# A change to a kernel

A Trainium2 kernel in raw Bass. Each change is traced through the code before it is run; then its result is given, and at the end why.

## The inputs

The reference program's inputs, by name, type and shape:

~~~text
x: float32 [6250, 256]
src: int32 [106250]
dst: int32 [106250]
edge_weight: float32 [106250]
L0_gnn_weight: float32 [256, 256]
L0_gnn_bias: float32 [256]
L1_gnn_W: float32 [256, 256]
L1_gnn_b: float32 [256]
L1_gnn_mag_w: float32 [1, 256]
L1_gnn_mag_b: float32 [1]
L1_gnn_attn_w: float32 [1, 512]
L2_gnn_W: float32 [256, 256]
L2_gnn_a: float32 [1, 512]
L3_gnn_w_neigh: float32 [256, 256]
L3_gnn_w_self: float32 [256, 256]
L3_gnn_b_self: float32 [256]
~~~

## The kernel

This version passes the check below. Parts that the changes do not touch are left out, as marked.

~~~python
from contextlib import ExitStack
import concourse.bass as bass
from concourse import mybir
P = 128
F32 = mybir.dt.float32
BF16 = mybir.dt.bfloat16
I32 = mybir.dt.int32
ALU = mybir.AluOpType
ACT = mybir.ActivationFunctionType
AX = mybir.AxisListType
N, D, E = 6250, 256, 106250
NB = -(-N // P)
TAIL = N - (NB - 1) * P
ET = -(-E // P)
EC = -(-ET // P)
W = D + 3
AUX, AUX2, AUX3 = D, D + 1, D + 2
RING = 16
HALF = RING // 2
S_REAL = ET + NB - 1
ITERS = -(-S_REAL // RING)
S = ITERS * RING
assert S - S_REAL <= 1
SH = S // 2
UN = 7
assert ITERS % 2 == 1
assert NB % UN == 0 and SH <= 512 and TAIL > 96
OUTER = NB // UN
ACC_BANKS = 4
SLOTS = 40
GR = 20
NG = S // GR
TURNS = S // SLOTS
BATCH = 5
HOTS = 10
CMP = 10
SUBS = GR // BATCH
OWN = 4
BIG = 2e30
LATE = 17
HALVES = ((0, 28), (28, NB))
BY_DVE = 5
FINISH = {(4, 6): (0, 1), (5, 3): (2,), (5, 6): (3,), (6, 3): (4,), (6, 6): (5, 6)}
SQ_ACT = 37
CW = S + 4
assert S % SLOTS == 0 and SLOTS == 2 * GR
GR0 = 16
NG0 = S // GR0
SLOTS0 = 3 * GR0
B0 = GR0 // 2
HOTS0 = 8
X2_ACT = 3 * UN
LAND = 4
# ... lines 54 to 59 stand in the diff
def gnn_program(nc, x, src, dst, edge_weight, w0, bias0, w1, b1, mag_w, mag_b, attn_w, w2, a2,
                w_neigh, w_self, b_self, out):
    with ExitStack() as ctx:
        def sb(name, shape, dt=F32):
            return ctx.enter_context(nc.sbuf_tensor(name, shape, dt))
        sems = {}
        def sem(name):
            if name not in sems:
                sems[name] = ctx.enter_context(nc.semaphore(name))
            return sems[name]
        X = sb("X", [P, NB, D])
        H = sb("H", [P, NB, W])
        A = sb("A", [P, NB, W])
        G = sb("G", [P, RING, W])
        onehot = sb("onehot", [P, RING, P])
        plain = sb("plain", [P, RING, P], BF16)
        src_tab = sb("src_tab", [P, S], I32)
        dst_tab = sb("dst_tab", [P, S])
        w_tab = sb("w_tab", [P, S])
        misc = sb("misc", [P, S])
        block_tab = misc[64:65, 0:S].bitcast(I32)
        same_tab = sb("same_tab", [P, S])
        bias_s = misc[32:33, 0:D]
        ones_row = misc[32:33, D:D + P]
        iota_b = sb("iota_b", [P, P], BF16)
        iota_node = sb("iota_node", [P, P])
        iota_part = sb("iota_part", [P, 1])
        ident = sb("ident", [P, P])
        wT = {n: sb(n, [P, 2, w]) for n, w in (("w0T", D + 1), ("w1T", W), ("w2T", D + 2), ("wnT", D), ("wsT", D))}
        zero_col = sb("zero_col", [P, 1])
        wide_rows = sb("wide_rows", [P, 4, D])
        wide = {n: wide_rows[:, j, :] for j, n in enumerate(("mag", "at_s", "at_t", "bb"))}
        wide["a_src"], wide["a_dst"] = wide["mag"], wide["at_s"]
        mag_b_col = sb("mag_b_col", [P, 1])
        bias_1 = wide_rows[:, 0:2, :].rearrange("p j d -> p (j d)")[:, 0:W]
        u_parts = wide["bb"].bitcast(BF16)
        vT = onehot[:, :, :].rearrange("p k e -> p (k e)")[:, 0:UN * D].rearrange("p (k d) -> p k d", k=UN)
        junk = G[:, 0:UN, 0:D]
        square_out = plain[:, 0:8, :].bitcast(F32).rearrange("p k e -> p (k e)").rearrange("p (k d) -> p k d", k=2)
        stats = G[:, UN:, :].rearrange("p k w -> p (k w)")[:, 0:NB * 6].rearrange("p (b c) -> p b c", b=NB)
        mv = sb("mv", [P, NB, 2])
        cut = mv[:, :, :].rearrange("p b c -> p (b c)")[0:GR, 0:(P + 2) // 2].bitcast(BF16)[:, 0:P + 1]
        cols = sb("cols", [P, 36, NB])
        ecols = sb("ecols", [P, 18, RING])
        coef = sb("coef", [P, 2, GR0])
        x_flat = X[:, :, :].rearrange("p b d -> p (b d)")
        ring0 = x_flat[:, 0:SLOTS0 * W].rearrange("p (k w) -> p k w", k=SLOTS0)
        ident_b = sb("ident_b", [P, P], BF16)
        tiny = sb("tiny", [P, 8])
        table = nc.dram_tensor("table", [NB * P, W], F32, kind="Internal").ap()
        rows_dram = nc.dram_tensor("rows_dram", [S, P], BF16, kind="Internal").ap()
        cuts_dram = nc.dram_tensor("cuts_dram", [S, P + 1], BF16, kind="Internal").ap()
        links_dram = nc.dram_tensor("links_dram", [3, CW], BF16, kind="Internal").ap()
        own_dram = nc.dram_tensor("own_dram", [P, S], F32, kind="Internal").ap()
        x_dram = nc.dram_tensor("x_dram", [NB * P, D], F32, kind="Internal").ap()
        psum = ctx.enter_context(nc.psum_tensor("psum", [P, 8, 512], F32))
        iota_psum = psum[:, 6, P:2 * P]
        turned = [psum[:, k, 0:D] for k in range(4)]
# ... lines 118 to 124 stand in the diff
            return cols[:, ncol[name], :]
        def colb(name, b):
            c = col(name)
            return c[:, bass.ds(b, 1)]
        a_flat = A[:, :, :].rearrange("p b w -> p (b w)")
        h_flat = H[:, :, :].rearrange("p b w -> p (b w)")
        ring = x_flat[:, 0:SLOTS * W].rearrange("p (k w) -> p k w", k=SLOTS)
        run_max = x_flat[0:GR, SLOTS * W:SLOTS * W + P]
        back_max = x_flat[0:GR, SLOTS * W + P:SLOTS * W + 2 * P]
        assert SLOTS * W + 2 * P <= NB * D
        g_flat = G[:, :, :].rearrange("p k w -> p (k w)")
        oht = g_flat[:, 0:2 * B0 * P].rearrange("p (m k e) -> p m k e", m=2, k=B0)
        o = 2 * B0 * P
        hot_n = g_flat[:, o:o + B0 * P].bitcast(BF16).rearrange("p (m k e) -> p m k e", m=2, k=B0)
        o += B0 * P
        JW = D + GR0 // 2
        junk0 = g_flat[:, o:o + 4 * JW].rearrange("p (q m e) -> p q m e", q=2, m=2)
        assert o + 4 * JW <= RING * W
        hots0 = onehot[:, 0:HOTS0, :]
        equal0 = onehot[:, HOTS0:RING, :].rearrange("p k e -> p (k e)").bitcast(BF16).rearrange("p (k e) -> p k e", k=GR0)
        rows0 = plain[:, :, :].rearrange("p (m k) e -> p m k e", m=2)
        x_again = [g_flat[:, m * UN * D:(m + 1) * UN * D].rearrange("p (k d) -> p k d", k=UN) for m in range(2)]
        RSW = NG * (P + 1)
        cuts = g_flat[0:GR, 0:RSW // 2].bitcast(BF16).rearrange("p (g e) -> p g e", g=NG)
        equal = g_flat[:, RSW // 2:RSW // 2 + GR * P // 2].bitcast(BF16).rearrange("p (k e) -> p k e", k=GR)
        assert RSW % 2 == 0 and RSW // 2 + GR * P // 2 <= RING * W
        hots = onehot[:, 0:HOTS, :]
        spare = onehot[:, HOTS:, :].rearrange("p k e -> p (k e)")
        plain_flat = plain[:, :, :].rearrange("p k e -> p (k e)")
        dst_rows = plain_flat[:, 0:2 * BATCH * P].rearrange("p (m k e) -> p m k e", m=2, k=BATCH)
        hot_t = spare[:, 0:BATCH * P].bitcast(BF16).rearrange("p (m k e) -> p m k e", m=2, k=BATCH)
        no_link = plain_flat[0:1, 0:CW]
        no_pass = plain_flat[0:1, CW:2 * CW]
        no_back = spare[0:1, 0:CW // 2].bitcast(BF16)
        ones0 = spare[0:1, 5 * P:6 * P]
        late_v = spare[:, 0:D]
        assert 2 * CW <= RING * P and CW // 2 <= 5 * P
        not_own = w_tab[:, :]
        e_flat = ecols[:, :, :].rearrange("p a b -> p (a b)")
        e_names = ("dot0", "dot1", "om", "d2", "den", "inv", "sn2", "sn", "clip", "r", "scale", "ln_p", "ln_m", "log")
        def en(name):
            return e_flat[:, e_names.index(name) * GR0:(e_names.index(name) + 1) * GR0]
        zg = [e_flat[:, 0:GR], e_flat[:, GR:2 * GR]]
        cg = [e_flat[:, 2 * GR:3 * GR], e_flat[:, 3 * GR:4 * GR]]
        tg = e_flat[:, 4 * GR:5 * GR]
        cand = e_flat[:, 5 * GR:6 * GR]
        ends_at = e_flat[0:1, 6 * GR:8 * GR + 2]
        run_row, back_row = ends_at[:, 0:GR + 1], ends_at[:, GR + 1:2 * GR + 2]
# ... lines 173 to 231 left out
        def half(name, h):
            return col(name)[:, HALVES[h][0]:HALVES[h][1]]
        def part_of(t, c):
            return t[:, c * UN:c * UN + UN]
        def sweep(eng, chain, step, then=None):
# ... lines 237 to 265 left out
        def _(sp):
# ... lines 267 to 285 left out
            sp.dma_start(wide["bb"], bias0.rearrange("(p d) -> p d", p=1).to_broadcast([P, D])).then_inc(sem("weights_in"), 16)
            for name, row in (("at_s", attn_w[:, 0:D]), ("at_t", attn_w[:, D:2 * D])):
                sp.dma_start(wide[name], row.to_broadcast([P, D])).then_inc(sem("vectors_in"), 16)
            with nc.allow_non_contiguous_dma(reason="a column"):
                sp.dma_start(wT["w1T"][:, :, AUX:AUX + 1], mag_w.rearrange("o (c p) -> p c o", p=P)).then_inc(sem("vectors_in"), 16)
# ... lines 291 to 344 left out
            for name, row in (("a_src", a2[:, 0:D]), ("a_dst", a2[:, D:2 * D])):
                sp.dma_start(wide[name], row.to_broadcast([P, D])).then_inc(sem("vectors_in"), 16)
# ... lines 347 to 379 left out
        def _(pool):
# ... lines 381 to 402 left out
            pool.memset(A[:, :, :], 0.0).then_inc(sem("sums_zero"), 1)
# ... lines 404 to 409 left out
        def _(pe):
# ... lines 411 to 437 left out
            def turn(n, source, b):
                j = n * NB + b
                if n == 0:
                    pe.wait_ge(sem("mixed"), NB + b + 1)
# ... lines 442 to 588 left out
            transform(0, A, wT["w0T"], D + 1)
# ... lines 590 to 594 left out
            transform(3, A, wT["wnT"], D)
        @block.scalar
        def _(act):
            chain = Chain(act, "act_step")
            def func(out_, in_, f, **kw):
                kw.setdefault("bias", zero_col[:, 0:1])
                return act.activation(out_, in_, f, **kw)
# ... lines 602 to 610 left out
            def weigh0(s):
# ... lines 612 to 614 left out
                func(hots0[:, s % HOTS0, :], equal0[:, s % GR0, :], ACT.Identity,
                     scale=coef[:, s // GR0 % 2, s % GR0:s % GR0 + 1]).then_inc(sem("hot_w"), 1)
# ... lines 617 to 625 left out
            def edge_logs(g):
                act.wait_ge(sem("sn_clipped"), g + 1)
                func(en("ln_p"), en("clip"), ACT.Ln, bias=tiny[:, 1:2])
                func(en("ln_m"), en("clip"), ACT.Ln, bias=tiny[:, 1:2], scale=-1.0).then_inc(sem("logs"), 1)
# ... lines 630 to 650 left out
            def weigh(q, i, t):
# ... lines 652 to 654 left out
                func(hots[:, t % HOTS, :], equal[:, t % GR, :], ACT.Identity,
                     scale=cg[t // GR][:, t % GR:t % GR + 1]).then_inc(sem("hot_w"), 1)
# ... lines 657 to 682 left out
            def norm_first(b):
                func(H[:, b, 0:D], X[:, b, :], ACT.Relu, bias=col("nmr")[:, b:b + 1],
                     scale=col("rstd")[:, b:b + 1]).then_inc(sem("normed_first"), 1)
# ... lines 686 to 693 left out
            def norm_block(n, b):
                if b % UN == 0:
                    act.wait_ge(sem("rstd_part"), (n - 1) * OUTER + b // UN + 1)
                func(H[:, b, 0:D], X[:, b, :], ACT.Relu, bias=col("nmr")[:, b:b + 1],
                     scale=col("rstd")[:, b:b + 1]).then_inc(sem("normed"), 1)
# ... lines 699 to 702 left out
            def norm_and_turn(n, squares=False):
                if n > 1:
                    root_part(n, 0)
                for b in range(NB + 3):
# ... lines 707 to 710 left out
                    if squares and b > 2:
                        act.wait_ge(sem("product_kept"), n * NB + b + 2)
                        square_block(H[:, b - 3, 0:D], "mm", b - 3, 3 * NB + b - 3)
# ... lines 714 to 721 left out
                square_first(b)
            act.wait_ge(sem("rows_kept"), 1)
            for b in range(FREE, NB):
                norm_first(b)
            for b in range(UN, X2_ACT):
                square_first(b)
            def asked(n):
                act.wait_ge(sem("arg_ready"), n)
            asked(1)
            func(tiny[:, 3:4], tiny[:, 2:3], ACT.Sqrt).then_inc(sem("value_ready"), 1)
            asked(2)
            func(tiny[:, 4:5], tiny[:, 3:4], ACT.Tanh).then_inc(sem("value_ready"), 1)
            weighted_layer0()
            def roots(n, h, *pairs):
                asked(n)
                for out_, in_ in pairs:
                    ins = func(half(out_, h), half(in_, h), ACT.Sqrt)
                ins.then_inc(sem("value_ready"), 1)
            def logs(n, h):
                asked(n)
                func(half("ln_p", h), half("f1", h), ACT.Ln, bias=tiny[:, 1:2])
                func(half("ln_m", h), half("f1", h), ACT.Ln, bias=tiny[:, 1:2], scale=-1.0).then_inc(sem("value_ready"), 1)
            def tanhs(n, h, out_, in_):
                asked(n)
                func(half(out_, h), half(in_, h), ACT.Tanh).then_inc(sem("value_ready"), 1)
            for b in range(NB):
                act.wait_ge(sem("mixed"), b + 1)
                square_block(A[:, b, 0:D], "aa", b, b)
                if b == 28:
                    roots(3, 0, ("f0", "f0"))
                if b == 34:
                    tanhs(4, 0, "f0", "f0")
            roots(5, 1, ("f0", "f0"))
            for b in range(NB + 1):
                if b < NB:
                    act.wait_ge(sem("mixed"), NB + b + 1)
                    square_block(A[:, b, 0:D], "vv", b, NB + b)
                if b:
                    keep_turned(0, b - 1)
                if b == 4:
                    tanhs(6, 1, "f0", "f0")
                if b == 31:
                    roots(7, 0, ("f0", "f0"), ("f2", "f2"))
                if b == 35:
                    logs(8, 0)
                if b == 40:
                    tanhs(9, 0, "f3", "f3")
            roots(10, 1, ("f0", "f0"), ("f2", "f2"))
# ... lines 770 to 776 stand in the diff
                if b == 3:
                    logs(11, 1)
                if b == 8:
                    tanhs(12, 1, "f3", "f3")
                if b == 29:
                    roots(13, 0, ("f0", "f0"), ("f3", "rr"))
                if b == 33:
                    logs(14, 0)
                if b == 38:
                    tanhs(15, 0, "f1", "f0")
            roots(16, 1, ("f0", "f0"), ("f3", "rr"))
            logs(17, 1)
            root_part(1, 0)
            tanhs(18, 1, "f1", "f0")
            norm_and_turn(1, squares=True)
            asked(19)
            func(col("f0"), col("f0"), ACT.Sqrt)
            func(col("mag"), H[:, :, AUX], ACT.Sigmoid, bias=mag_b_col[:, 0:1]).then_inc(sem("value_ready"), 1)
            act.wait_ge(sem("scale_ready"), 1)
            for c in range(BY_DVE, OUTER):
                for b in part(c):
                    ins = func(H[:, b, 0:D], H[:, b, 0:D], ACT.Identity, scale=col("t1")[:, b:b + 1])
                ins.then_inc(sem("rows_scaled_act"), 1)
            weighted(0)
            for b in range(SQ_ACT):
                act.wait_ge(sem("combined"), b + 1)
                square_block(A[:, b, 0:D], "aa", b, 4 * NB + b)
            asked(20)
            chain(func(col("f0"), col("f0"), ACT.Sqrt))
            func(col("f1"), col("f0"), ACT.Tanh).then_inc(sem("value_ready"), 1)
            norm_and_turn(2)
            weighted(1)
            act.wait_ge(sem("weights_2"), 1)
            for b in range(NB + 1):
                if b < NB:
                    func(H[:, b, 0:D], A[:, b, 0:D], ACT.Relu, scale=col("t1")[:, b:b + 1]).then_inc(sem("elu_in"), 1)
                if b:
                    act.wait_ge(sem("elu_in"), b)
                    func(H[:, b - 1, 0:D], H[:, b - 1, 0:D], ACT.Exp, scale=-1.0).then_inc(sem("elu_exp"), 1)
            root_part(3, 0)
            for c in range(OUTER):
                if c + 1 < OUTER:
                    root_part(3, c + 1)
                for b in part(c):
                    norm_block(3, b)
            for b in range(NB):
                act.wait_ge(sem("late_turned"), b + 1)
                act.wait_ge(sem("late_product"), b)
# ... lines 825 to 828 left out
        def _(dve):
            chain = Chain(dve, "vec_step")
            ts, tt, stt = dve.tensor_scalar, dve.tensor_tensor, dve.scalar_tensor_tensor
# ... lines 832 to 868 left out
            for c in range(EC):
                ins = stt(pick[:, c, :], iota_s, t_end[:, c:c + 1], pick[:, c, :], ALU.is_le, ALU.mult)
# ... lines 871 to 880 left out
            tt(col("t0"), m0, m1, ALU.add)
            tt(col("t1"), v0, v1, ALU.add)
            chain(tt(col("t2"), m0, m1, ALU.subtract))
            ts(mv[:, :, 0], col("t0"), 0.5, None, ALU.mult)
            chain(stt(col("t2"), col("t2"), 0.25, col("t2"), ALU.mult, ALU.mult))
            stt(mv[:, :, 1], col("t1"), 1.0 / D, col("t2"), ALU.mult, ALU.add).then_inc(sem("var_ready"), 1)
            dve.wait_ge(sem("std_ready"), 1)
            chain(dve.reciprocal(col("rstd"), col("std")))
            stt(col("nmr"), mv[:, :, 0], -1.0, col("rstd"), ALU.mult, ALU.mult).then_inc(sem("rstd_ready"), 1)
            dve.wait_ge(sem("tables_summed"), 1)
            for h in range(2):
# ... lines 892 to 897 left out
                chain(stt(dst_tab[:, a:z], iota_s[:, a:z], -float(P), psum[:, h, 0:SH], ALU.mult, ALU.add))
# ... lines 899 to 940 left out
            def add_sum(q, i, t, at, same=None):
# ... lines 942 to 945 left out
                total = blk(A, at, 0, W)
                stt(total, total, same, psum[:, t % ACC_BANKS, 0:W], ALU.mult, ALU.add).then_inc(sem("sum_added"), 1)
            def equals(q, i, t):
                dve.wait_ge(sem("hot_w"), i * SLOTS + ((q + 1) * S + t + CMP))
                compare(equal[:, t % GR:t % GR + CMP, :], i * SLOTS + t, CMP, iota_psum).then_inc(sem("equal_in"), 1)
            def ring_in(q, i, h):
                for j in range(SUBS):
                    batch_in(dve, q, i, h % 2 * SUBS + j, h // 2)
            def guard(out_, in_, least=MIN_NORM ** 2):
                chain(ts(out_, in_, least, None, ALU.max))
            calls = [0]
            def scalar_func(ins):
                ins.then_inc(sem("arg_ready"), 1)
                calls[0] += 1
                dve.wait_ge(sem("value_ready"), calls[0])
            def ask(ins):
                ins.then_inc(sem("arg_ready"), 1)
                calls[0] += 1
            def answered():
                dve.wait_ge(sem("value_ready"), calls[0])
            def rows(source, k_scale, b):
                return ts(blk(source, b), blk(source, b), colb(k_scale, b), None, ALU.mult)
            dve.memset(H[:, :, AUX], -0.5)
            chain(dve.memset(H[:, :, AUX3], 0.0))
            dve.sem_inc(sem("aux_kept"), 1)
            for b in range(X2_ACT, NB):
                dve.wait_ge(sem("normed_first"), b + 1)
                if b >= X2_ACT + UN:
                    dve.wait_ge(sem("x2_dve"), b - X2_ACT - UN + 1)
                stt(junk[:, b % UN, :], H[:, b, 0:D], 1.0, H[:, b, 0:D], ALU.mult, ALU.mult,
                    accum_out=H[:, b, AUX2:AUX2 + 1]).then_inc(sem("x2_dve"), 1)
            dve.wait_ge(sem("x2_dve"), NB - X2_ACT)
            dve.wait_ge(sem("x2_act"), X2_ACT)
            chain(dve.tensor_copy(col("x2"), H[:, :, AUX2]))
            dve.wait_ge(sem("vectors_in"), 16 * 3)
            for j, name in ((AUX2, "at_s"), (AUX3, "at_t")):
                for c in range(2):
                    chain(stt(junk[:, c, :], wT["w1T"][:, c, 0:D], 1.0, wide[name], ALU.mult, ALU.mult,
                              accum_out=wT["w1T"][:, c, j:j + 1]))
                chain(stt(junk[:, 2, :], bias_1[:, 0:D], 1.0, wide[name], ALU.mult, ALU.mult,
                          accum_out=col("rho")[:, j - AUX2:j - AUX2 + 1]))
            dve.memset(bias_1[:, AUX:AUX + 1], 0.0)
            chain(dve.tensor_copy(bias_1[:, AUX2:W], col("rho")[:, 0:2]))
            chain(stt(junk[:, 0, :], wide["bb"], 1.0, wide["bb"], ALU.mult, ALU.mult, accum_out=tiny[:, 2:3]))
            scalar_func(ts(tiny[:, 2:3], tiny[:, 2:3], MIN_NORM ** 2, None, ALU.max))
            scalar_func(dve.reciprocal(tiny[:, 5:6], tiny[:, 3:4]))
            chain(tt(tiny[:, 5:6], tiny[:, 5:6], tiny[:, 4:5], ALU.mult))
            chain(ts(wide["bb"], wide["bb"], tiny[:, 5:6], None, ALU.mult))
            chain(stt(junk[:, 0, :], wide["bb"], 1.0, wide["bb"], ALU.mult, ALU.mult, accum_out=tiny[:, 6:7]))
            for c in range(2):
# ... lines 996 to 1001 stand in the diff
            ts(col("hl"), col("t1"), 0.5, None, ALU.mult)
            chain(dve.reciprocal(col("r"), col("t1")))
            chain(ts(col("r"), col("r"), 2.0, None, ALU.mult))
            dve.sem_inc(sem("rows0_free"), 1)
            dve.wait_ge(sem("table_stored"), 16 * OUTER)
            dve.tensor_copy(H[:, :, AUX], col("x2")).then_inc(sem("own_squares"), 1)
            def own_numbers(f):
                dve.wait_ge(sem(f"rows0_in{f % 2}"), 16 * (f // 2 + 1))
                if f >= 2:
                    dve.wait_ge(sem("hot_f"), f - 1)
                ts(hot_n[:, f % 2, :, :].rearrange("p k e -> p (k e)"), rows0[:, f % 2, :, :].rearrange("p k e -> p (k e)"),
                   iota_part[:, 0:1], None, ALU.is_equal).then_inc(sem("hot_n"), 1)
            def own_dot(s):
                k, q = s % GR0, s // GR0 % 2
                at = GR0 // 2 - 1 - k // 2
                dve.wait_ge(sem("own_row"), s + 1)
                if s % LAND == 0:
                    landed(dve, s)
                if s >= 2:
                    dve.wait_ge(sem("own_used"), s - 1)
                stt(junk0[:, q, k % 2, at:at + D + 1], psum[:, 4 + s % 4, 0:D + 1], 1.0, ring0[:, s % SLOTS0, 0:D + 1],
                    ALU.mult, ALU.mult, accum_out=en(f"dot{q}")[:, k:k + 1]).then_inc(sem("own_used"), 1)
            def equal_to(s):
                if s >= GR0:
                    dve.wait_ge(sem("hot_w"), GR + s - GR0 + 1)
                ts(equal0[:, s % GR0, :], iota_b[:, :], dst_tab[:, s:s + 1], None, ALU.is_equal).then_inc(sem("equal_0"), 1)
            def pairs(t):
                return t.rearrange("p (j m) -> p j m", m=2)
            def edge_distances(g):
                q, first = g % 2, g * GR0 % SLOTS0
                rows_ = ring0[:, first:first + GR0, :]
                y2 = rows_[:, :, AUX2]
                half = junk0[:, q, :, D:D + GR0 // 2][:, :, ::-1].rearrange("p m j -> p j m")
                dve.wait_ge(sem("own_used"), (g + 1) * GR0)
                ts(pairs(en("om")), half, 2.0, 1.0, ALU.mult, ALU.add)
                chain(stt(en("d2"), en(f"dot{q}"), -2.0, y2, ALU.mult, ALU.add))
                chain(tt(rows_[:, :, AUX3], en("d2"), en("om"), ALU.add))
                chain(tt(en("den"), en("om"), y2, ALU.mult))
                chain(tt(en("den"), rows_[:, :, AUX3], en("den"), ALU.subtract))
                chain(ts(en("inv"), en("den"), MIN_NORM, None, ALU.max))
                chain(dve.reciprocal(en("inv"), en("inv")))
                stt(en("d2"), en("d2"), 0.0, en("inv"), ALU.max, ALU.mult)
                chain(stt(en("den"), en("den"), 0.0, en("inv"), ALU.max, ALU.mult))
                chain(tt(en("den"), en("d2"), en("den"), ALU.mult))
                ts(en("sn2"), en("den"), MIN_NORM ** 2, None, ALU.max).then_inc(sem("sn2"), 1)
            def edge_scales(g):
                dve.wait_ge(sem("sn"), g + 1)
                ts(en("clip"), en("sn"), CLIP, None, ALU.min).then_inc(sem("sn_clipped"), 1)
                chain(dve.reciprocal(en("r"), en("sn")))
                chain(stt(en("r"), en("r"), 0.5, en("inv"), ALU.mult, ALU.mult))
                chain(tt(en("scale"), en("r"), w_tab[:, g * GR0:(g + 1) * GR0], ALU.mult))
            def edge_coefs(g):
                dve.wait_ge(sem("logs"), g + 1)
                chain(tt(en("log"), en("ln_p"), en("ln_m"), ALU.subtract))
                tt(coef[:, g % 2, :], en("log"), en("scale"), ALU.mult).then_inc(sem("coefs"), 1)
            dve.wait_ge(sem("sums_zero"), 1)
            for g in range(-3, NG0):
                if g >= 0:
                    at = blocks_at(mybir.EngineType.DVE, g * GR0, GR0)
                for k in range(GR0):
                    if g >= 0:
                        add_sum(-1, 0, g * GR0 + k, at[k])
                    if 0 <= g + 2 < NG0:
                        own_dot((g + 2) * GR0 + k)
                    if 0 <= g * GR0 + k + 12 < S:
                        equal_to(g * GR0 + k + 12)
                    if k == 0 and 0 <= g + 1 < NG0:
                        edge_distances(g + 1)
                    if k == 2 and g + 3 < NG0:
                        own_numbers(2 * (g + 3))
                    if k == 4 and 0 <= g + 1 < NG0:
                        edge_scales(g + 1)
                    if k == 8 and 0 <= g + 1 < NG0:
                        edge_coefs(g + 1)
                    if k == 11 and g + 3 < NG0:
                        own_numbers(2 * (g + 3) + 1)
# ... lines 1078 to 1089 stand in the diff
            def keep_product(n, b, out_):
                dve.wait_ge(sem("product"), n * NB + b + 1)
                return dve.tensor_copy(out_, product[(n * NB + b) % 4][:, 0:out_.shape[1]]).then_inc(sem("product_kept"), 1)
            def mobius(h, x2, y2, xy):
                num1, t1, inv = half("num1", h), half("t1", h), half("inv", h)
                chain(stt(num1, half(xy, h), 2.0, y2, ALU.mult, ALU.add))
                tt(t1, half(x2, h), y2, ALU.mult)
                chain(ts(num1, num1, 1.0, None, ALU.add))
                chain(stt(t1, half(xy, h), 2.0, t1, ALU.mult, ALU.add))
                chain(ts(t1, t1, 1.0, MIN_NORM, ALU.add, ALU.max))
                chain(dve.reciprocal(inv, t1))
            def half_log(h):
                chain(tt(half("t3", h), half("ln_p", h), half("ln_m", h), ALU.subtract))
                chain(ts(half("t3", h), half("t3", h), 0.5, None, ALU.mult))
                chain(dve.reciprocal(half("t4", h), half("f0", h)))
# ... lines 1105 to 1110 stand in the diff
                chain(tt(half("t1", h), half("f0", h), half("r", h), ALU.mult))
                chain(ts(half("t1", h), half("t1", h), MIN_NORM, None, ALU.max))
                chain(dve.reciprocal(half("t2", h), half("t1", h)))
                ask(tt(half("f0", h), half("t1", h), half("hl", h), ALU.mult))
            def move_3(h):
                answered()
                chain(tt(half("t2", h), half("t2", h), half("r", h), ALU.mult))
                chain(tt(half("kk", h), half("f0", h), half("t2", h), ALU.mult))
                tt(half("xy", h), half("kk", h), half("xa", h), ALU.mult)
# ... lines 1120 to 1131 stand in the diff
                answered()
                ask(ts(half("f1", h), half("f0", h), CLIP, None, ALU.min))
            def turn_3(h):
                answered()
                half_log(h)
                chain(tt(half("t3", h), half("t3", h), half("t4", h), ALU.mult))
                ask(tt(half("f3", h), half("f2", h), half("t3", h), ALU.mult))
            def turn_4(h):
                answered()
                rho, hl = half("rho", h), half("hl", h)
                chain(dve.reciprocal(half("t4", h), half("f2", h)))
# ... lines 1143 to 1158 stand in the diff
                half_log(h)
                chain(tt(half("f2", h), half("t3", h), half("t4", h), ALU.mult))
                chain(tt(half("f3", h), half("f3", h), half("f2", h), ALU.mult))
                ask(ts(half("f0", h), half("f3", h), MIN_NORM, None, ALU.max))
            def log_4(h):
                answered()
                t1, t2 = half("t1", h), half("t2", h)
                chain(dve.reciprocal(t1, half("f0", h)))
                chain(tt(t1, t1, half("f1", h), ALU.mult))
                chain(tt(t2, t1, half("f0", h), ALU.mult))
                chain(ts(t2, t2, MIN_NORM, None, ALU.max))
                chain(dve.reciprocal(t2, t2))
                tt(t1, t1, half("f2", h), ALU.mult)
# ... lines 1172 to 1181 stand in the diff
                if j == 31:
                    move_1(0)
                if j == 36:
                    move_2(0)
# ... lines 1186 to 1195 stand in the diff
                    dve.wait_ge(sem("product_kept"), 4 + j - 6)
                    dot(j - 7, A[:, j - 7, 0:D], A[:, j - 7, 0:D], "mm")
                if j == 1:
                    move_1(1)
                if j == 6:
                    move_2(1)
                if j == 12:
                    move_3(1)
                if j == 35:
                    turn_1(0)
                if j == 38:
                    clip_2(0)
                if j == 42:
                    turn_3(0)
# ... lines 1210 to 1219 stand in the diff
                if j == 1:
                    turn_1(1)
                if j == 5:
                    clip_2(1)
                if j == 10:
                    turn_3(1)
                if j == 15:
                    turn_4(1)
                if j == 31:
                    log_1(0)
                if j == 35:
                    clip_2(0)
                if j == 40:
                    log_3(0)
                if j == 45:
                    log_4(0)
            def block_stats(n, b):
                dve.wait_ge(sem("x_new"), (n - 1) * NB + b + 1)
                dve.bn_stats(out=stats[:, b, 0:6], in_=X[:, b, :]).then_inc(sem("stats"), 1)
            def var_part(n, c):
                dve.wait_ge(sem("stats"), (n - 1) * NB + c * UN + UN)
                now = part_of(stats, c)
                m0, m1, v0, v1 = now[:, :, 1], now[:, :, 4], now[:, :, 2], now[:, :, 5]
                two, odd, off = part_of(col("msum"), c), part_of(col("vsum"), c), part_of(col("moff"), c)
                tt(off, m0, m1, ALU.subtract)
                tt(odd, v0, v1, ALU.add)
                chain(tt(two, m0, m1, ALU.add))
                chain(stt(off, off, 0.25, off, ALU.mult, ALU.mult))
                stt(mv[:, c * UN:c * UN + UN, 1], odd, 1.0 / D, off, ALU.mult, ALU.add).then_inc(sem("var_part"), 1)
            def finish_part(n, c):
                dve.wait_ge(sem("std_part"), (n - 1) * OUTER + c + 1)
                chain(dve.reciprocal(part_of(col("rstd"), c), part_of(col("std"), c)))
                stt(part_of(col("nmr"), c), part_of(col("msum"), c), -0.5, part_of(col("rstd"), c), ALU.mult,
                    ALU.mult).then_inc(sem("rstd_part"), 1)
            def norm_pipe(n, update, evac, part_done):
                for c in range(-2, OUTER):
                    for k in range(UN):
                        if c >= 0:
                            evac(c * UN + k)
                        if c + 2 < OUTER:
                            update((c + 2) * UN + k)
                            if k:
                                block_stats(n, (c + 2) * UN + k - 1)
                        if k == 3 and 0 <= c + 1 < OUTER:
                            finish_part(n, c + 1)
                    if c + 2 < OUTER:
                        block_stats(n, (c + 2) * UN + UN - 1)
                        var_part(n, c + 2)
                    if c >= 0 and part_done is not None:
                        part_done(c)
            def add_to_x(b):
                return stt(X[:, b, :], A[:, b, 0:D], col("t1")[:, b:b + 1], X[:, b, :], ALU.mult,
                           ALU.add).then_inc(sem("x_new"), 1)
            def best_scores(i, h):
                ring_in(0, i, h)
                at = ring[:, h % 2 * GR:h % 2 * GR + GR, :]
                chain(tt(tg, at[:, :, AUX3], not_own[:, bass.ds(i * SLOTS + h * GR, GR)], ALU.add))
                tt(cand, tg, at[:, :, AUX2], ALU.max).then_inc(sem("scores"), 1)
            def row_maxima(i, h):
                chain(dve.tensor_copy(cut, blk(cuts, i * 2 + h, 0, P + 1)))
                dve.wait_ge(sem("scores_t"), i * 2 + (h + 1))
                dve.tensor_tensor_scan(run_max, cut[:, 0:P], psum[0:GR, 4, 0:P], -BIG, ALU.add, ALU.max)
                dve.tensor_tensor_scan(back_max[:, ::-1], cut[:, 1:P + 1][:, ::-1], psum[0:GR, 4, 0:P][:, ::-1], -BIG,
# ... lines 1283 to 1296 left out
            def group_maxima(i, h):
                dve.wait_ge(sem("links_t"), i * 2 + (h + 1))
                chain(dve.tensor_copy(links, psum[0:GR, 6, 0:2]))
                chain(dve.tensor_tensor_scan(back_max, cut[:, 0:P], psum[0:GR, 4, 0:P], links[:, 0:1], ALU.add, ALU.max))
                dve.tensor_tensor_scan(run_max[:, ::-1], cut[:, 1:P + 1][:, ::-1], back_max[:, ::-1], links[:, 1:2],
# ... lines 1302 to 1307 left out
            def fade_first(i, h):
                dve.wait_ge(sem("fade_t"), i * 2 + (h + 1))
                chain(stt(fade_1, psum[:, 7, P:P + 1], -1.0, is_first[:, bass.ds(i * 2 + h, 1)], ALU.add, ALU.mult))
# ... lines 1311 to 1345 left out
            def split_u():
                dve.memset(u_parts, 0.0)
                parts = u_parts.rearrange("p (b c) -> p c b", c=OWN)[:, :, 0:NB]
                chain(dve.tensor_copy(col("t0"), col("u")))
                for c in range(3):
                    chain(dve.tensor_copy(parts[:, c, :], col("t0")))
                    if c < 2:
                        chain(tt(col("t0"), col("t0"), parts[:, c, :], ALU.subtract))
# ... lines 1354 to 1360 left out
            def leaky_exponents(i, h):
# ... lines 1362 to 1369 left out
                stt(zg[h % 2], tg, -1.0, cand, ALU.mult, ALU.min).then_inc(sem("z_ready"), 1)
# ... lines 1371 to 1416 left out
            def add_hidden(b):
                stt(X[:, b, :], H[:, b, 0:D], col("t1")[:, b:b + 1], X[:, b, :], ALU.mult,
# ... lines 1419 to 1433 left out
            scalar_func(ts(col("f0"), col("mm"), 1e-24, None, ALU.max))
            chain(dve.reciprocal(col("t1"), col("f0")))
            chain(stt(col("t1"), col("mag"), 1.5, col("t1"), ALU.mult, ALU.mult))
            dve.sem_inc(sem("scale_ready"), 1)
            dve.memset(H[:, :, AUX], 1.0)
            tt(H[:, :, AUX2], H[:, :, AUX2], col("t1"), ALU.mult)
            chain(tt(H[:, :, AUX3], H[:, :, AUX3], col("t1"), ALU.mult))
            chain(ts(H[:, :, AUX3], H[:, :, AUX3], -1.0, -1e9, ALU.mult, ALU.add))
            for c in range(OUTER):
                if c < BY_DVE:
                    for b in part(c):
                        ins = rows(H, "t1", b)
# ... lines 1446 to 1453 left out
            chain(ts(col("t0"), A[:, :, AUX], 1e-10, None, ALU.add))
            chain(dve.reciprocal(col("t0"), col("t0")))
            for b in range(NB):
                stt(A[:, b, 0:D], A[:, b, 0:D], col("t0")[:, b:b + 1], H[:, b, 0:D], ALU.mult, ALU.add).then_inc(sem("combined"), 1)
            dve.wait_ge(sem("combined"), NB)
            for b in range(SQ_ACT, NB):
                ins = stt(junk[:, b % UN, :], A[:, b, 0:D], 1.0, A[:, b, 0:D], ALU.mult, ALU.mult,
                          accum_out=col("aa")[:, b:b + 1])
# ... lines 1462 to 1464 left out
            for c in range(2):
                for j, name in enumerate(("a_src", "a_dst")):
                    chain(stt(junk[:, 2 * c + j, :], wT["w2T"][:, c, 0:D], 1.0, wide[name], ALU.mult, ALU.mult,
                              accum_out=wT["w2T"][:, c, D + j:D + j + 1]))
            dve.wait_ge(sem("squared"), 4 * NB + SQ_ACT)
            scalar_func(ts(col("f0"), col("aa"), MIN_NORM ** 2, None, ALU.max))
            chain(dve.reciprocal(col("t1"), col("f0")))
            chain(tt(col("t1"), col("t1"), col("f1"), ALU.mult))
            chain(tt(col("t2"), col("t1"), col("f0"), ALU.mult))
            ts(col("t3"), col("t2"), 0.95, None, ALU.is_gt)
            chain(ts(col("t4"), col("t2"), 1e-8, None, ALU.add))
            chain(dve.reciprocal(col("t4"), col("t4")))
# ... lines 1477 to 1483 left out
            def scores_in(c):
                dve.wait_ge(sem("product_kept"), 4 + 2 * NB + c * UN + UN)
                chain(dve.tensor_copy(part_of(col("u"), c), H[:, c * UN:c * UN + UN, AUX]))
                dve.memset(H[:, c * UN:c * UN + UN, AUX], 1.0).then_inc(sem("scores_in"), 1)
# ... lines 1488 to 1492 left out
            chain(tt(A[:, NB - 1, AUX:AUX + 1], A[:, NB - 1, AUX:AUX + 1], tiny[:, 7:8], ALU.add))
            chain(dve.reciprocal(col("t0"), A[:, :, AUX]))
            chain(ts(col("t1"), col("t0"), -1.0, None, ALU.mult))
            dve.sem_inc(sem("weights_2"), 1)
            dve.memset(H[:, :, AUX:W], 1.0)
            def weighed(b):
                dve.wait_ge(sem("elu_in"), b + 1)
                ts(A[:, b, 0:D], A[:, b, 0:D], 0.0, col("t0")[:, b:b + 1], ALU.max, ALU.mult).then_inc(sem("weighed"), 1)
            def elu(b):
                dve.wait_ge(sem("elu_exp"), b + 1)
                dve.wait_ge(sem("weighed"), b + 1)
                stt(A[:, b, 0:D], H[:, b, 0:D], -1.0, A[:, b, 0:D], ALU.add, ALU.add).then_inc(sem("elu"), 1)
            def add_elu(b):
                dve.wait_ge(sem("x_back1" if b >= UN else "x_back0"), 2 * 16 * (OUTER - 1) if b >= UN else 32)
                dve.wait_ge(sem("elu"), b + 1)
                tt(X[:, b, :], X[:, b, :], A[:, b, 0:D], ALU.add).then_inc(sem("x_new"), 1)
            for j in range(NB + 3):
# ... lines 1510 to 1515 left out
                if j >= 3:
# ... lines 1517 to 1520 left out
                    for f in FINISH.get((c, k), ()):
# ... lines 1522 to 1525 left out
            chain(ts(col("t0"), A[:, :, AUX], 1.0, None, ALU.max))
            chain(dve.reciprocal(col("t0"), col("t0")))
            for j in range(NB + 4):
                if j < NB:
                    rows(A, "t0", j).then_inc(sem("means"), 1)
# ... lines 1531 to 1549 left out
~~~

## The check

Each version is built for the chip and then run in the instruction-level simulator with its race detector on. The run must end, and the outputs must be finite and agree with the reference within bounds. A version can fail by a data race, a semaphore race, a deadlock, NaN or inf, wrong values, a read of memory that it has not written, or a refusal by the build. The simulator fills memory that was never written with NaN and refuses most reads of bytes that still belong to an earlier tile.

## Change 1, to the kernel above

~~~diff
--- before.py
+++ after.py
@@ -54,6 +54,7 @@
 assert S % GR0 == 0 and SLOTS0 * W <= NB * D and 4 * OWN <= SLOTS
 FAR = 1 << 20
 MIN_NORM, LN_EPS = 1e-15, 1e-5
+TINY, LEAST = 1e-8, 1e-16
 CLIP = 0.99999988079071044921875
 MAX_BALL = 1.0 - 1e-5
 LAYERS = 4
@@ -118,7 +119,9 @@
         product = [psum[:, 4 + k, 0:W] for k in range(4)]
         late_turned, late_product = psum[:, 4, 0:D], psum[:, 5, 0:D]
         ncol = {}
+        also = {"al2": "mag", "om2": "u", "iom": "msum", "omg": "vsum"}
         def col(name):
+            name = also.get(name, name)
             if name not in ncol:
                 ncol[name] = len(ncol)
                 assert len(ncol) <= 36
@@ -770,7 +773,7 @@
             for b in range(NB + 1):
                 if b < NB:
                     act.wait_ge(sem("mixed"), 2 * NB + b + 1)
-                    func(H[:, b, 0:D], A[:, b, 0:D], ACT.Relu).then_inc(sem("cut"), 1)
+                    func(H[:, b, 0:D], A[:, b, 0:D], ACT.Relu, scale=col("al")[:, b:b + 1]).then_inc(sem("cut"), 1)
                 if b:
                     act.wait_ge(sem("cut"), b)
                     square_block(H[:, b - 1, 0:D], "rr", b - 1, 2 * NB + b - 1)
@@ -996,6 +999,9 @@
                 chain(stt(junk[:, 1 + c, :], wT["w0T"][:, c, 0:D], 1.0, wide["bb"], ALU.mult, ALU.mult,
                           accum_out=wT["w0T"][:, c, D:D + 1]))
             chain(ts(col("om"), col("x2"), -1.0, 1.0, ALU.mult, ALU.add))
+            chain(ts(col("omg"), col("om"), TINY, None, ALU.add))
+            tt(col("om2"), col("omg"), col("omg"), ALU.mult)
+            dve.reciprocal(col("iom"), col("omg"))
             chain(ts(col("t0"), col("om"), MIN_NORM, None, ALU.max))
             chain(dve.reciprocal(col("t1"), col("t0")))
             chain(ts(col("t1"), col("t1"), 2.0, MIN_NORM, ALU.mult, ALU.max))
@@ -1078,12 +1084,9 @@
             dve.wait_ge(sem("sum_added"), ACC_BANKS + S)
             chain(dve.memset(X[:, NB - 1, :], 0.0))
             dve.sem_inc(sem("x_padded"), 1)
-            chain(ts(col("t0"), A[:, :, AUX3], -1.0, None, ALU.mult))
-            def scale(b, name):
-                rows(A, name, b).then_inc(sem("scaled"), 1)
-            def mix(q, b, other, name):
-                dve.wait_ge(sem("scaled"), q * NB + b + 1)
-                stt(A[:, b, 0:D], other, col(name)[:, b:b + 1], A[:, b, 0:D], ALU.mult, ALU.add).then_inc(sem("mixed"), 1)
+            chain(stt(col("t0"), A[:, :, AUX3], -1.0, col("iom"), ALU.mult, ALU.mult))
+            def mix(b, times, name, plus):
+                stt(A[:, b, 0:D], times, col(name)[:, b:b + 1], plus, ALU.mult, ALU.add).then_inc(sem("mixed"), 1)
             def dot(b, left, right, name):
                 stt(junk[:, b % UN, :], left, 1.0, right, ALU.mult, ALU.mult,
                     accum_out=col(name)[:, b:b + 1]).then_inc(sem("dotted"), 1)
@@ -1105,6 +1108,8 @@
             def move_1(h):
                 dve.wait_ge(sem("squared"), HALVES[h][1])
                 dve.wait_ge(sem("dotted"), HALVES[h][1])
+                tt(half("xa", h), half("xa", h), half("omg", h), ALU.mult)
+                chain(tt(half("aa", h), half("aa", h), half("om2", h), ALU.mult))
                 ask(ts(half("f0", h), half("aa", h), MIN_NORM ** 2, None, ALU.max))
             def move_2(h):
                 answered()
@@ -1120,12 +1125,18 @@
                 chain(tt(half("t1", h), half("kk", h), half("kk", h), ALU.mult))
                 chain(tt(half("y2", h), half("t1", h), half("aa", h), ALU.mult))
                 mobius(h, "x2", half("y2", h), "xy")
+                chain(ts(half("num1", h), half("num1", h), TINY, None, ALU.add))
                 tt(half("al", h), half("num1", h), half("inv", h), ALU.mult)
+                dve.reciprocal(half("t2", h), half("num1", h))
                 chain(tt(half("be", h), half("om", h), half("kk", h), ALU.mult))
-                chain(tt(half("be", h), half("be", h), half("inv", h), ALU.mult))
+                tt(half("be", h), half("be", h), half("omg", h), ALU.mult)
+                chain(tt(half("al2", h), half("al", h), half("al", h), ALU.mult))
+                chain(tt(half("be", h), half("be", h), half("t2", h), ALU.mult))
             def turn_1(h):
                 dve.wait_ge(sem("squared"), NB + HALVES[h][1])
                 dve.wait_ge(sem("dotted"), NB + HALVES[h][1])
+                tt(half("vv", h), half("vv", h), half("al2", h), ALU.mult)
+                chain(tt(half("mm", h), half("mm", h), half("al2", h), ALU.mult))
                 ts(half("f0", h), half("vv", h), MIN_NORM ** 2, None, ALU.max)
                 ask(ts(half("f2", h), half("mm", h), MIN_NORM ** 2, None, ALU.max))
             def clip_2(h):
@@ -1143,16 +1154,22 @@
                 chain(tt(rho, half("f3", h), half("t4", h), ALU.mult))
                 chain(tt(half("t1", h), rho, rho, ALU.mult))
                 chain(tt(hl, half("t1", h), half("mm", h), ALU.mult))
-                chain(tt(half("xy", h), rho, A[:, HALVES[h][0]:HALVES[h][1], AUX], ALU.mult))
+                chain(tt(half("t2", h), rho, half("al", h), ALU.mult))
+                chain(tt(half("xy", h), half("t2", h), A[:, HALVES[h][0]:HALVES[h][1], AUX], ALU.mult))
                 chain(ts(half("y2", h), half("xy", h), 0.0, tiny[:, 6:7], ALU.mult, ALU.add))
                 mobius(h, "hl", half("y2", h), "xy")
+                chain(ts(half("num1", h), half("num1", h), TINY, None, ALU.add))
                 ts(half("be", h), hl, -1.0, 1.0, ALU.mult, ALU.add)
-                chain(tt(half("al", h), half("num1", h), rho, ALU.mult))
-                tt(half("be", h), half("be", h), half("inv", h), ALU.mult)
-                chain(tt(half("al", h), half("al", h), half("inv", h), ALU.mult))
+                chain(tt(half("t2", h), half("num1", h), half("t2", h), ALU.mult))
+                chain(ts(half("t2", h), half("t2", h), LEAST, None, ALU.add))
+                tt(half("al", h), half("t2", h), half("inv", h), ALU.mult)
+                chain(dve.reciprocal(half("t2", h), half("t2", h)))
+                chain(tt(half("be", h), half("be", h), half("t2", h), ALU.mult))
+                chain(tt(half("al2", h), half("al", h), half("al", h), ALU.mult))
             def log_1(h):
                 dve.wait_ge(sem("squared"), 2 * NB + HALVES[h][1])
                 dve.wait_ge(sem("dotted"), 2 * NB + HALVES[h][1])
+                chain(tt(half("aa", h), half("aa", h), half("al2", h), ALU.mult))
                 ask(ts(half("f0", h), half("aa", h), MIN_NORM ** 2, None, ALU.max))
             def log_3(h):
                 answered()
@@ -1172,10 +1189,8 @@
                 chain(ts(t2, t2, MAX_BALL, 1.0, ALU.mult, ALU.min))
                 chain(tt(t1, t1, t2, ALU.mult))
             for j in range(NB + 2):
-                if j < NB:
-                    scale(j, "om")
                 if 0 <= j - 1 < NB:
-                    mix(0, j - 1, H[:, j - 1, 0:D], "t0")
+                    mix(j - 1, H[:, j - 1, 0:D], "t0", A[:, j - 1, 0:D])
                 if j >= 2:
                     dve.wait_ge(sem("mixed"), j - 1)
                     dot(j - 2, H[:, j - 2, 0:D], A[:, j - 2, 0:D], "xa")
@@ -1186,10 +1201,8 @@
                 if j == 41:
                     move_3(0)
             for j in range(NB + 7):
-                if j < NB:
-                    scale(j, "be")
                 if 0 <= j - 1 < NB:
-                    mix(1, j - 1, H[:, j - 1, 0:D], "al")
+                    mix(j - 1, A[:, j - 1, 0:D], "be", H[:, j - 1, 0:D])
                 if 0 <= j - 6 < NB:
                     keep_product(0, j - 6, A[:, j - 6, 0:D + 1])
                 if 0 <= j - 7 < NB:
@@ -1210,10 +1223,8 @@
                 if j == 46:
                     turn_4(0)
             for j in range(NB + 2):
-                if j < NB:
-                    scale(j, "al")
                 if 0 <= j - 1 < NB:
-                    mix(2, j - 1, wide["bb"], "be")
+                    mix(j - 1, wide["bb"], "be", A[:, j - 1, 0:D])
                 if j >= 2:
                     dve.wait_ge(sem("mixed"), 2 * NB + j - 1)
                     dot(j - 2, A[:, j - 2, 0:D], A[:, j - 2, 0:D], "aa")
~~~

### Trace

1. The hunks, in order.
   - Constants `TINY, LEAST = 1e-8, 1e-16` are added.
   - `also` maps `al2`, `om2`, `iom`, `omg` onto the columns `mag`, `u`, `msum`, `vsum` of `cols`.
   - ScalarE's `cut` Relu takes `scale=col("al")[:, b:b + 1]`.
   - DVE setup writes `omg`, `om2`, `iom` after `om`.
   - `t0` gains the factor `iom`; `scale` and the semaphore `scaled` go; `mix` becomes one `stt`, still incrementing `mixed`.
   - `move_1` rescales `xa`, `aa`; `move_3` computes `al`, `al2` and a new `be`; `turn_1` rescales `vv`, `mm`; `turn_4` builds `t2`, `al`, `be`, `al2`; `log_1` rescales `aa`.
   - The three loops lose their `scale` calls and pass new operands to `mix`.

2. Algebra of the first mix. Formerly A became `om*A + t0*H`, with t0 = -AUX3. Now it is `A + (t0/omg)*H`, the old value over omg. The dot `xa` is short by omg and the square `aa` by omg². `move_1` multiplies by `omg` and by `om2`. These agree, up to 1e-8 in omg.

3. Second mix. Formerly v = be*A + al*H, with be = om*kk*inv and al = num1*inv. Dividing by al gives H + A*(om*kk/num1), and the stored A needs another omg. The new lines form om*kk, times `omg`, times `t2`, the reciprocal of `num1`. So v' = v/al, and `turn_1` restores `vv` and `mm` with `al2`; `mm` comes from the product of v', which is linear. Agreed.

4. Third mix. The kept product is the true one over al. `t2 = rho*al` makes `xy = t2*A[AUX]` true; `hl = rho²*mm` uses the restored `mm`. The new al is num1*t2*inv, and be = (1-hl)/(num1*t2), in which inv cancels. A'' is the old result over the new al. ScalarE's Relu applies `al`, so H and `rr` are true; `log_1` multiplies `aa` by the new `al2`. Does a later reader want the unscaled A? `add_hidden` reads H with `t1`; its caller is left out. `add_to_x` reads A, but a later layer combines A afresh (`combined`). Apart from ScalarE's Relu and the next layer's `add_sum`, which multiplies what A holds by `same`, nothing printed reads A'' after its dot.

5. Aliased columns. No new name enters `ncol`, since `name = also.get(name, name)` precedes the count and all four targets are used elsewhere, so the 36 limit is untouched. Lifetimes: `iom` is last read at `t0`, `om2` in `move_1(1)`, `omg` in `move_3(1)` (second loop, j = 12), `al2` in `log_1(1)`. Printed writers of `msum` and `vsum` are in `var_part`, for n ≥ 1; `mag` is written by ScalarE after `asked(19)`; `u` is written in `scores_in`. The first norm uses `t0`, `t1`, `t2`. Each alias is written under its name before being read. No clash is printed.

6. Same-engine visibility on DVE. The Trainium skill's Vector engine page says the pipeline drain does not make a read-after-write safe, so each dependent pair here needs a wait or an explicit drain.
   - Setup: `om`, `omg` chained; `om2` and `iom` unchained, but chained ops follow long before `t0` and `move_1`.
   - `move_1`: `xa` unchained, then `aa` chained, then f0 reads `aa`.
   - `move_3`: `num1` chained; `al` and `t2` unchained; `be` chained; `be*omg` reads the chained `be`; `al2` chained reads `al`, one chained op back; `be*t2` follows the chained `al2`, so `be*omg` is complete.
   - `turn_1`: `vv` unchained, `mm` chained, then both are read.
   - `turn_4`: `t2` chained before `xy`; `mobius` touches only num1, t1, inv; `be` unchained, then `t2` chained twice; `al` unchained, the reciprocal chained, the `be` product chained, then `al2` reads `al`.
   Every read-after-write closes at a chain.

7. One write-after-read: `tt(half("al"), half("t2"), half("inv"))` is unchained and `reciprocal(half("t2"), half("t2"))` overwrites its input next. Is that a race? The skill gives VectorE a strict FIFO, so the earlier op starts on `t2` first. Its exception concerns stale reads of fresh writes, the opposite direction. The later write likely does not precede the earlier read.

8. Removed waits. `mix` no longer waits on `scaled`, whose printed incrementer and waiter are both gone; other uses in left-out lines cannot be seen. Who orders A now?
   - First loop: A comes from `add_sum`, with `dve.wait_ge(sem("sum_added"), ACC_BANKS + S)` before it. At j = 1, mix(0); at j = 2, dot(0) waits mixed ≥ 1; at j = 50, dot(48) waits mixed ≥ 49.
   - Second loop: mix(0) at j = 1 reads A that the dots already waited for. ScalarE's "aa" square also reads that block; `move_1(0)` waited squared ≥ 28, which covers blocks 0 to 27. `move_1(1)` at j = 1 waits squared ≥ 49 before block 28 is written at j = 29.
   - Third loop: mix(0) reads a kept product; the second loop's dot waited `product_kept` ≥ 4 + j - 6, at the last trip j = 55 ≥ 53, which is all 49.
   `mixed` still gains 49 per loop, so the ScalarE waits (b+1, 49+b+1, 98+b+1) hold, as does PE's `NB + b + 1`.

9. ScalarE reading `al`. For b < 28, `turn_4(0)` at j = 46 of the second loop writes it and its chains finish before any third mix increments `mixed`. For b ≥ 28, `turn_4(1)` at j = 15 precedes mix(28) at j = 29. While ScalarE reads columns 0 to 27, DVE writes columns 28 up, so the bytes differ. No later writer of `al` is printed. A [P, 1] scale is legal for ACTIVATE.

10. Halves and counts. `turn_1(0)` at j = 35 comes after dot(28) was issued, so dotted ≥ 49+28 can be met. `log_1(0)` at j = 31 needs 98+28; dot(29) has been issued. Rescaling the low half of `aa`, `vv` or `mm` does not overlap ScalarE's or DVE's writes to the high half. Each column is rescaled once per fill: `aa` is refilled in the third loop, after `move_3(1)` has read it.

11. NaN or inf from the divisions? In a padded row with H = 0 and sums 0, vv = 0 and the logs cancel, so rho = 0 and `t2` is 0 before `LEAST`. Then t2 = 1e-16, its reciprocal 1e16, be about 1e16, A'' = 1e16*bb, its square sum about 1e32*|bb|², below 3e38. al2 is about 1e-32, still a normal fp32, and the product returns |bb|². Finite and right. For real rows `num1` could be near zero only by chance; then v' grows as al shrinks and the product is unchanged in relative error. omg near zero would need x2 within rounding of 1; a normalised row of 256 features has a larger x2, and TINY covers exact equality.

12. Operand legality. `wide["bb"]` and H as `stt` tensor inputs are SBUF [P, D] starting at partition 0; the in-place output is elementwise. `stt` with two tensors has no 2-port mode, so aliasing A with its input is safe.

13. Weighing. No ordering fault and no algebraic error is found. The riskiest new access is ScalarE's read of `al`, closed by `act.wait_ge(sem("mixed"), 2 * NB + b + 1)` after the chained `turn_4`. The leftover risk is numerical, in division by `num1` and `t2`, together with left-out users of the aliased columns. The forecast is a pass.

Verdict before the run: it passes the check (chance of passing: 80 in 100).

### Result

The version passed the check. It also gave the right result on a Trainium2 chip.

## Why change 1 passed

A near version produced NaN or inf:

~~~text
NonfiniteError: cols has 22 nonfinite elements, 0.818452380952381%
~~~

From that version to this one:

~~~diff
--- before.py
+++ after.py
@@ -55,5 +55,5 @@
 FAR = 1 << 20
 MIN_NORM, LN_EPS = 1e-15, 1e-5
-TINY = 1e-8
+TINY, LEAST = 1e-8, 1e-16
 CLIP = 0.99999988079071044921875
 MAX_BALL = 1.0 - 1e-5
@@ -1162,4 +1162,5 @@
                 ts(half("be", h), hl, -1.0, 1.0, ALU.mult, ALU.add)
                 chain(tt(half("t2", h), half("num1", h), half("t2", h), ALU.mult))
+                chain(ts(half("t2", h), half("t2", h), LEAST, None, ALU.add))
                 tt(half("al", h), half("t2", h), half("inv", h), ALU.mult)
                 chain(dve.reciprocal(half("t2", h), half("t2", h)))
~~~

The restructuring divides out a factor in each mix and restores it later, so every divisor must be nonzero on all 128 partitions, padded rows included. The weakest place is `turn_4`, where `be` is divided by `t2`, built from `num1`, `rho` and the earlier `al`. On an all-zero row the two logs are equal, `rho` is 0, and `t2` is 0. The line `chain(ts(half("t2", h), half("t2", h), LEAST, None, ALU.add))` makes it 1e-16 first. The reciprocal is then about 1e16, the squared sum about 1e32 times |bb|², within fp32, and `al2` of about 1e-32 brings it back.

The near version lacks only that line and its constant. Its message counts 22 nonfinite elements, 0.81845 percent, which gives 2688 elements: 128 partitions times the 21 columns of the second half, `(28, NB)`. TAIL is 6250 - 48*128 = 106, so 128 - 106 = 22 padded rows. That matches one column entry for each of them. The instruction that makes the nonfinite elements is likely `reciprocal(half("t2", h), half("t2", h))`; the message names only `cols`.

The kernel before the change multiplied by `num1`, `rho` and `inv` in `turn_4` and did not invert `t2` there; `log_4` inverts `t2` only after a floor of `MIN_NORM`. The deciding rule, that the reciprocal of zero is not finite, comes from the code and the message.

The trace in hindsight. The forecast was right. Step 11 decided it: it followed a padded row to `t2` = 0 before `LEAST`, then to 1e-16, 1e16, 1e32 and 1e-32, which recount correctly. The near version's 22 elements equal the padded rows, which confirms that path. 

Step 11 assumed H = 0 in padded rows, which rests partly on left-out lines; the count of 22 supports it. Step 5 covered only printed users of the aliased columns, and step 4 only printed readers of A; the passing run and the right chip result settle both for this input. That real rows keep `num1` away from zero was a judgement, settled for these inputs only.

To carry over. When a rescaling stores a value divided by a per-row factor, evaluate that factor on padded all-zero rows, and check that the line before its reciprocal keeps it nonzero while the squared result stays within fp32.
